# A change to a kernel

A Trainium2 kernel in raw Bass. Each change is traced through the code before it is run; then its result is given, and at the end why.

## The inputs

From the reference program:

~~~python
kernel_name = 'mk_recurrent_d1_jaxref_r8_b58ba0'
_drawn_inputs = setup_inputs
def setup_inputs(seed: int=0):
    np.random.seed(seed)
    _w = jnp.asarray
    def _L0_attn_setup():
        import jax, jax.numpy as jnp
        import numpy as np
        EMBED_DIM = 256
        NUM_HEADS = 32
        HEAD_DIM = EMBED_DIM // NUM_HEADS
        BATCH = 2
        SEQ_LEN = 256
        key = jax.random.key(seed)
        ks = jax.random.split(key, 5)
        scale = 1.0 / np.sqrt(EMBED_DIM)
        x = jax.random.normal(ks[0], (BATCH, SEQ_LEN, EMBED_DIM), dtype=jnp.float32)
        Wq = jax.random.normal(ks[1], (EMBED_DIM, EMBED_DIM), dtype=jnp.float32) * scale
        Wk = jax.random.normal(ks[2], (EMBED_DIM, EMBED_DIM), dtype=jnp.float32) * scale
        Wv = jax.random.normal(ks[3], (EMBED_DIM, EMBED_DIM), dtype=jnp.float32) * scale
        Wo = jax.random.normal(ks[4], (EMBED_DIM, EMBED_DIM), dtype=jnp.float32) * scale
        return {'x': x, 'Wq': Wq, 'Wk': Wk, 'Wv': Wv, 'Wo': Wo}
    _L0_attn_in = _L0_attn_setup()
    def _L0_ffn_setup():
        import jax, jax.numpy as jnp
        import numpy as np
        N_GROUP = 8
        TOPK_GROUP = 3
        TOP_K = 6
        ROUTED_SCALE = 1.0
        key = jax.random.key(seed)
        ks = jax.random.split(key, 8)
        B, S, H, I, E = (2, 256, 256, 128, 32)
        SI = 2 * I
        s = 0.02
        return {'hidden_states': jax.random.normal(ks[0], (B, S, H), jnp.float32), 'gate_weight': jax.random.normal(ks[1], (E, H), jnp.float32) * s, 'w1': jax.random.normal(ks[2], (E, I, H), jnp.float32) * s, 'w2': jax.random.normal(ks[3], (E, H, I), jnp.float32) * s, 'w3': jax.random.normal(ks[4], (E, I, H), jnp.float32) * s, 'sw1': jax.random.normal(ks[5], (SI, H), jnp.float32) * s, 'sw2': jax.random.normal(ks[6], (H, SI), jnp.float32) * s, 'sw3': jax.random.normal(ks[7], (SI, H), jnp.float32) * s}
    _L0_ffn_in = _L0_ffn_setup()
    _d = {'L0_attn_x': _L0_attn_in['x'], 'L0_attn_Wq': _L0_attn_in['Wq'], 'L0_attn_Wk': _L0_attn_in['Wk'], 'L0_attn_Wv': _L0_attn_in['Wv'], 'L0_attn_Wo': _L0_attn_in['Wo'], 'L0_ffn_gate_weight': _L0_ffn_in['gate_weight'], 'L0_ffn_w1': _L0_ffn_in['w1'], 'L0_ffn_w2': _L0_ffn_in['w2'], 'L0_ffn_w3': _L0_ffn_in['w3'], 'L0_ffn_sw1': _L0_ffn_in['sw1'], 'L0_ffn_sw2': _L0_ffn_in['sw2'], 'L0_ffn_sw3': _L0_ffn_in['sw3']}
    _x0 = _d['L0_attn_x']
    _d['L0_attn_x'] = jax.random.normal(jax.random.fold_in(jax.random.key(seed), 1), (8, 512, 256), dtype=_x0.dtype)
    del _x0
    return _d
def setup_inputs(seed=0):
    import zlib
    import numpy as np
    out = dict(_drawn_inputs(seed))
    spreads = {}
    factors = {'L0_attn_Wq': 7.196,
     'L0_attn_Wk': 7.267,
     'L0_attn_Wv': 7.167,
     'L0_attn_Wo': 7.189,
     'L0_ffn_gate_weight': 8.0,
     'L0_ffn_w1': 8.0,
     'L0_ffn_w2': 8.0,
     'L0_ffn_w3': 8.0,
     'L0_ffn_sw1': 7.606,
     'L0_ffn_sw2': 7.551,
     'L0_ffn_sw3': 7.53}
    for name, (base, spread) in spreads.items():
        noise = np.random.default_rng([zlib.crc32(name.encode()), seed]).standard_normal(out[name].shape)
        drawn = base * np.exp(spread * noise) if base else spread * noise
        out[name] = jnp.asarray(drawn.astype(out[name].dtype))
    for name, factor in factors.items():
        out[name] = (out[name] * factor).astype(out[name].dtype)
    return out
~~~

## The kernel

This version passes the check below. Parts that the changes do not touch are left out, as marked.

~~~python
from contextlib import ExitStack
import numpy as np
import concourse.bass as bass
from concourse import mybir
ALU = mybir.AluOpType
ACT = mybir.ActivationFunctionType
F32 = mybir.dt.float32
BF16 = mybir.dt.bfloat16
F16 = mybir.dt.float16
I32 = mybir.dt.int32
I16 = mybir.dt.int16
AX_X = mybir.AxisListType.X
P = 128
B, S, H = 8, 512, 256
T = B * S
TILES = T // P
TB = S // P
HC = H // P
E, I, SI = 32, 128, 256
GROUPS, TOP_GROUPS, TOP_K = 8, 3, 6
PER_GROUP = E // GROUPS
HEAD_DIM = 8
SCALE = 1.0 / float(np.sqrt(HEAD_DIM))
EPS = 1e-5
XN_RING = 3
BATCH_ROWS = TB * TOP_K
WEXP = HC * 2 * I + H
PART = 256
EB = E // B
HALF = EB // 2
X_UP, W_UP = 256.0, 64.0
PARTS = ((0, 0), (0, 1), (1, 0))
SHARED = ((0, 0), (1, 0), (0, 1))
SLOT_TILES = T * TOP_K // P + E
PAIRS, DEEP = SLOT_TILES // 2, 6
RING = 2 * DEEP
FIELDS, FIELD = 6, 5
WORDS = -(-SLOT_TILES // FIELDS)
GATHERS = TILES * TOP_K
GATHER_PAIRS = GATHERS // 2
GATH_RING = 16
BEHIND = 4 * DEEP + 2
SLOTS = SLOT_TILES * P
FIRST_PAGES = tuple(-(-((t + 1) * TOP_K + E - 1) // 4) * 4 for t in range(TB))
WARM = 28
# ... lines 46 to 49 left out
def in_steps(*stages):
    for s in range(min(-lead for _, lead, _ in stages), max(n - lead for _, lead, n in stages)):
        for stage, lead, n in stages:
            if 0 <= s + lead < n:
                stage(s + lead)
def gated_attention_moe(nc, x, wq, wk_, wvT, wo, gwT, wexp, sw13T, sw2T, out):
    with ExitStack() as ctx:
        def sb(name, shape, dt=F32):
            return ctx.enter_context(nc.sbuf_tensor(name, shape, dt))
        def sem(name):
            return ctx.enter_context(nc.semaphore(name))
        def sems(name, n):
            return [sem(f"{name}{i}") for i in range(n)]
        slots_d = nc.dram_tensor("slots_d", [SLOTS, H], F32).ap()
        ysh_d = nc.dram_tensor("ysh_d", [T, H], F32).ap()
        table_d = nc.dram_tensor("table_d", [2 * WORDS], I16).ap()
        x_b, ysh_b = (a.rearrange("(b t p) c -> b p t c", t=TB, p=P) for a in (x, ysh_d))
        x_t, ysh_t, out_t = (a.rearrange("(t p) c -> t p c", p=P) for a in (x, ysh_d, out))
# ... lines 68 to 70 left out
        early = sb("early", [P, 9632])
        def carve(n, dt=F32):
            places["at"] += n
            v = early[:, places["at"] - n:places["at"]]
            return v if dt == F32 else v.bitcast(dt)
        def chunks(v, c=HC):
            return v.rearrange("p (c n) -> p c n", c=c)
        xn = [chunks(carve(TB * H), TB) for _ in range(XN_RING)]
        xnT = [chunks(carve(HC * S)) for _ in range(2)]
        w_q, w_k, w_vT, w_o, sw2 = (chunks(carve(HC * H)) for _ in range(5))
        raw_at = (2 * TB * H, 2 * HC * S + XN_RING * TB * H + 5 * HC * H)
        raw_last = [early[:, at:at + HALF * WEXP].rearrange("p (e c) -> p e c", e=HALF) for at in raw_at]
        sw13_raw = w_all[:, (E - 2) * WEXP:(E - 2) * WEXP + 2 * HC * SI]
        sw13 = sb("sw13", [P, 2, 2, HC, SI], F16)
# ... lines 85 to 87 left out
        ident = sb("ident", [P, P])
        tri = sb("tri", [P, P], BF16)
        ones = sb("ones", [P, P], BF16)
        work = sb("work", [P, 9 * 512 + 1024])
        def part(at, n, c=None):
            return chunks(work[:, at:at + n], c) if c else work[:, at:at + n]
        g_s, a_s, p_s, r_s, m_s = (part(512 * k, 512, HC) for k in range(5))
        silu_s = [part(2560 + 512 * k, 512) for k in range(2)]
        hT_s = part(3584, 1024, HC)
        y_s = part(4608, 1024, TB)
        mx, nmx, rsum, rinv = (sb(n, [P, HC]) for n in ("mx", "nmx", "rsum", "rinv"))
        slot = part(0, RING * H, RING)
        at = RING * H
        xT = [part(at + 2 * H * k, 2 * H).bitcast(F16).rearrange("p (s h c n) -> p s h c n", s=2, h=2, c=HC)
              for k in range(2)]
        at += 4 * H
        silu_e, h_e = ([part(at + (2 * n + k) * 2 * I, 2 * I, 2) for k in range(2)] for n in range(2))
        at += 8 * I
        hT_e = [part(at + 2 * P * k, 2 * P).bitcast(F16).rearrange("p (s h n) -> p s h n", s=2, h=2) for k in range(2)]
        at += 4 * P
        assert at <= work.shape[1]
        gath = early[:, 0:GATH_RING * H].rearrange("p (k c) -> p k c", k=GATH_RING)
        at = raw_at[0] + HALF * WEXP
        w_packed = early[0:1, at:at + WORDS]
        assert at + WORDS <= GATH_RING * H <= XN_RING * TB * H + HC * S
        at = XN_RING * TB * H + HC * S
        y_e = early[:, at:at + RING * H].rearrange("p (k c) -> p k c", k=DEEP)
        at += RING * H
        x_l, ysh_l, g_l, o_l = ([early[:, at + (2 * n + k) * H:at + (2 * n + k + 1) * H] for k in range(2)] for n in range(4))
# ... lines 117 to 141 left out
        at = places["at"] - BATCH_ROWS * E - 5 * gfull - 7 * full
# ... lines 143 to 155 left out
        ps = ctx.enter_context(nc.psum_tensor("ps", [P, 8, 512], F32))
# ... lines 157 to 170 left out
        s_xn = sem("s_xn")
# ... lines 172 to 190 left out
        s_zero = sem("s_zero")
        s_first_pads = sems("s_first_pads", TB)
        s_pads = sems("s_pads", B)
        s_disp = sems("s_disp", XN_RING)
        s_g_ps, s_a_ps, s_s_ps, s_r_ps, s_m_ps = (sem(f"s_{n}_ps") for n in "gasrm")
        s_g, s_a, s_p, s_r, s_m = (sem(f"s_{n}") for n in "gaprm")
        s_ab_ps = sem("s_ab_ps")
# ... lines 198 to 206 left out
        s_ri = sem("s_ri")
        s_ysh = sems("s_ysh", 2)
        s_slot = sems("s_slot", DEEP)
        s_eT_ps, s_eab_ps, s_ehT_ps, s_ey_ps = (sem(n) for n in ("s_eT_ps", "s_eab_ps", "s_ehT_ps", "s_ey_ps"))
        s_eThi, s_eT, s_esilu, s_eh = (sem(n) for n in ("s_eThi", "s_eT", "s_esilu", "s_eh"))
        s_ehThi, s_ehT, s_ey = (sem(n) for n in ("s_ehThi", "s_ehT", "s_ey"))
        s_store = sems("s_store", DEEP)
        s_gath = sems("s_gath", GATH_RING)
        s_xl, s_yshl, s_out = (sems(n, 2) for n in ("s_xl", "s_yshl", "s_out"))
        s_acc, s_gate, s_sg, s_o = (sem(n) for n in ("s_acc", "s_gate", "s_sg", "s_o"))
        def turned_half(v, n):
            return v[:, :, 2 * n * P:(2 * n + 2) * P]
        def turned_psum(n):
            return chunks(ps[:, 2 + n, :])
        def count_bank(b):
            return 2 if b == 0 else 5
# ... lines 223 to 225 left out
        def raw_weights(b):
            return w_all[:, (b + 1) * (EB * WEXP):(b + 2) * (EB * WEXP)].rearrange("p (e c) -> p e c", e=EB)
        def rank_of(at):
            return at - at % TOP_K + TOP_K - 1 - at % TOP_K
        def up(p):
            return ps[:, 2 + p % 2, :].rearrange("p (h w n) -> p h w n", h=2, w=2)
        def rows_of(b):
            return s_all[:, b * TB * H:(b + 1) * TB * H]
        block = ctx.enter_context(nc.Block())
        ENG = mybir.EngineType
        @block.sync
        def _(sp):
            def load_x(b):
                sp.dma_start(rows_of(b).rearrange("p (t c) -> p t c", c=H), x_b[b]).then_inc(s_x[b], 16)
# ... lines 240 to 262 left out
                             pad[:].unsqueeze(1).to_broadcast([P, to - at, H])).then_inc(s_pads[b], 16)
                at = to
            sp.wait_ge(s_h, (B - 1) * HC + 1)
            sp.wait_ge(s_disp[2], 16 * BATCH_ROWS * 2)
            sp.wait_ge(s_at, 2 * (B - 1))
            for k in range(2):
                at = ((B - 1) * EB + k * HALF) * WEXP
# ... lines 270 to 272 left out
            with nc.allow_non_contiguous_dma(reason="a small table"):
                sp.dma_start(table_d.unsqueeze(1), table[0:2 * WORDS, :]).then_inc(s_table_d, 16)
            sp.wait_ge(s_table_d, 16)
            sp.dma_start(w_packed.bitcast(I16), table_d.unsqueeze(0)).then_inc(s_tables, 16)
            sp.wait_ge(s_tables, 16)
            for k, n in enumerate((3, 3, 2)):
                sp.wait_ge(s_disp[k], 16 * BATCH_ROWS * n)
            sp.wait_ge(s_at, 2 * B)
            for k in range(2):
                sp.wait_ge(s_ysh[k], 16 * (B // 2))
            sp.wait_ge(s_wlo, B * EB)
            def rows_of_pair(p):
                return slots_d[p * (2 * P):(p + 1) * (2 * P), :].rearrange("(h p) c -> p h c", p=P)
            def load_slots(p):
                k = p % DEEP
                if p >= DEEP:
                    sp.wait_ge(s_eT_ps, p - DEEP + 1)
                sp.dma_start(slot[:, 2 * k:2 * k + 2, :], rows_of_pair(p)).then_inc(s_slot[k], 16)
            def store_y(p):
                sp.wait_ge(s_ey, p + 1)
                sp.dma_start(rows_of_pair(p), y_e[:, p % DEEP, :].rearrange("p (h c) -> p h c", h=2)).then_inc(
                    s_store[p % DEEP], 16)
            def load_shared(q):
# ... lines 296 to 316 left out
        def _(pool):
            pool.memset(ident[:], 0.0).then_inc(s_const, 1)
            pool.memset(pad[:], 0.0).then_inc(s_const, 1)
            pool.memset(tri[:], 1.0).then_inc(s_const, 1)
            pool.memset(ones[:], 1.0).then_inc(s_const, 1)
            for r in (restart, restart4, restart8):
                pool.memset(r[:], 1.0).then_inc(s_const, 1)
            pool.iota(tile_i[:], pattern=[[P, 3]], base=0, channel_multiplier=3 * P).then_inc(s_const, 1)
            pool.wait_ge(s_const, 8)
            pool.affine_select(out=ident[:], in_=ident[:], compare_op=ALU.not_equal, fill=1.0,
                               base=0, pattern=[[-1, P]], channel_multiplier=1).then_inc(s_const, 1)
            pool.affine_select(out=tri[:], in_=tri[:], compare_op=ALU.is_gt, fill=0.0,
                               base=0, pattern=[[1, P]], channel_multiplier=-1).then_inc(s_const, 1)
            for r, n in ((restart, E), (restart4, TB), (restart8, GROUPS)):
                pool.memset(r[:].rearrange("p (t e) -> p t e", e=n)[:, :, 0:1], 0.0).then_inc(s_const, 1)
            def let_pass(b, n):
                nxt = b + 1 < B
                due = {4: (s_s_ps, b + 1), 8: (s_y_ps, 2 * b + 1), 10: (s_r_ps, b + 1), 12: (s_y_ps, 2 * b + 2),
                       14: (s_m_ps, b + 1), 18: (s_at_ps, 2 * b + 2)}
                if nxt:
                    due.update({2: (s_xt_ps, 2 * b + 4), 6: (s_lg_ps, b + 2), 16: (s_cnt, b + 2),
                                20: (s_ab_ps, HC * b + HC + 1), 22: (s_a_ps, b + 2)})
                if b == 0:
                    n -= 4
                if n in due:
                    pool.wait_ge(*due[n])
            for b in range(B):
                pool.wait_ge(s_xn, b * TB + TB)
                pool.wait_ge(s_slots, b + 1)
                if b >= 1:
                    pool.wait_ge(s_pads[b], 16)
                for t in range(TB):
                    if b == 0:
                        pool.wait_ge(s_first_pads[t], 16)
                    for k in range(TOP_K):
                        at = b * BATCH_ROWS + t * TOP_K + k
                        let_pass(b, t * TOP_K + k)
                        pool.indirect_dma_start(slots_d[:, :], bass.IndirectOffsetOnAxis(ap=slot_at[:, at:at + 1], axis=0),
                                                xn[b % XN_RING][:, t, :], None).then_inc(s_disp[b % XN_RING], 16)
            stored = 0
            for at in range(GATHERS):
                pages = at + E
                complete = min(-(-pages // 2), PAIRS)
                for pair in range(stored, complete):
                    pool.wait_ge(s_store[pair % DEEP], 16 * (pair // DEEP + 1))
                stored = complete
                if at >= GATH_RING:
                    pool.wait_ge(s_acc, at - GATH_RING + 1)
                ahead = at // 2 + 20
                if at % 2 == 0:
                    pool.wait_ge(s_eab_ps, min(ahead + 1, PAIRS))
                else:
                    pool.wait_ge(s_ehT_ps, min(ahead, PAIRS))
                pool.indirect_dma_start(gath[:, at % GATH_RING, :], None, slots_d[:, :],
                                        bass.IndirectOffsetOnAxis(ap=slot_at[:, rank_of(at):rank_of(at) + 1], axis=0),
                                        bounds_check=SLOTS - 1, oob_is_err=False).then_inc(s_gath[at % GATH_RING], 16)
        @block.scalar
        def _(act):
            act.dma_start(g_w[:], gwT.rearrange("(c p) n -> p c n", p=P)).then_inc(s_gw, 16)
            def root(b):
                act.wait_ge(s_var, b + 1)
                act.activation(std[:], var[:], ACT.Sqrt).then_inc(s_std, 1)
            def normal(b, n):
                act.wait_ge(s_rstd, b)
                if b >= XN_RING:
                    act.wait_ge(s_disp[b % XN_RING], 16 * BATCH_ROWS * (b // XN_RING))
                    act.wait_ge(s_g_ps, (b - XN_RING + 1) * HC)
                for t in (2 * n, 2 * n + 1):
                    act.activation(xn[b % XN_RING][:, t, :], rows_of(b)[:, t * H:(t + 1) * H], ACT.Identity,
                                   bias=shift[:, t:t + 1], scale=rstd[:, t:t + 1]).then_inc(s_xn, 1)
            def weights_of_rows(b):
                act.wait_ge(s_ri, b + 1)
                for c in range(HC):
                    act.activation(p_s[:, c, :], p_s[:, c, :], ACT.Copy, scale=rinv[:, c:c + 1]).then_inc(s_p, 1)
            def turned(b):
                for n in range(2):
                    act.wait_ge(s_xt_ps, b * 2 + n + 1)
                    act.activation(turned_half(xnT[b % 2], n), turned_psum(n), ACT.Copy).then_inc(s_xt, 1)
            def gate_scores(b):
                act.wait_ge(s_lg_ps, b + 1)
                if b >= 1:
                    act.wait_ge(s_shift, b)
                act.activation(logits, ps[:, 4, 0:full], ACT.Copy).then_inc(s_lg, 1)
                for n in range(2):
                    act.activation(turned_half(xnT16[:, 0], n), turned_psum(n), ACT.Copy, scale=X_UP).then_inc(s_xthi, 1)
                act.wait_ge(s_shift, b + 1)
                act.activation(expd, shifted, ACT.Exp).then_inc(s_exp, 1)
                if b + 1 < B:
                    root(b + 1)
# ... lines 406 to 410 left out
            def high_weights_last():
                act.wait_ge(s_wlast, 32)
                act.wait_ge(s_wlo, (B - 1) * EB)
                for k in range(2):
                    act.activation(weights_of(B - 1, 0)[:, k * HALF:(k + 1) * HALF], raw_last[k], ACT.Copy,
                                   scale=W_UP).then_inc(s_whi, 1)
            def gram(b):
                act.wait_ge(s_g_ps, b * HC + HC)
                act.activation(g_s, chunks(ps[:, 0, :]), ACT.Copy).then_inc(s_g, 1)
            def batch(b):
                last = b == B - 1
                if not last:
                    act.dma_start(w_all[:, (b + 1) * (EB * WEXP):(b + 2) * (EB * WEXP)],
                                  wexp[:, b * (EB * WEXP):(b + 1) * (EB * WEXP)]).then_inc(s_wexp, 16)
                act.wait_ge(s_a_ps, b + 1)
                act.activation(a_s, chunks(ps[:, 1, :]), ACT.Copy).then_inc(s_a, 1)
                for m in range(HC):
                    act.wait_ge(s_ab_ps, b * HC + m + 1)
                    act.activation(silu_s[m], ps[:, 4 + 2 * m, :], ACT.Silu, scale=1.0 / (X_UP * W_UP)).then_inc(s_silu, 1)
                if not last:
                    turned(b + 1)
                act.wait_ge(s_nmx, b + 1)
                for c in range(HC):
                    act.activation(p_s[:, c, :], ps[:, 0, c * H:(c + 1) * H], ACT.Exp, bias=nmx[:, c:c + 1],
                                   scale=SCALE, accum_out=rsum[:, c:c + 1]).then_inc(s_ex, 1)
                if not last:
                    gate_scores(b + 1)
                weights_of_rows(b)
                if last:
                    high_weights_last()
                for n in range(2):
                    if n == 0 and b == 0:
                        for t in range(TB):
                            act.wait_ge(s_first_pads[t], 16)
                    elif n == 0:
                        act.wait_ge(s_ysh[(b - 1) % 2], 16 * ((b - 1) // 2) + 16)
                    act.wait_ge(s_y_ps, b * 2 + n + 1)
                    act.activation(y_s[:, 2 * n:2 * n + 2, :],
                                   ps[:, 6 + n, :].rearrange("p (t c) -> p t c", c=H), ACT.Copy).then_inc(s_y, 1)
                    if n == 0:
                        act.wait_ge(s_r_ps, b + 1)
                        act.activation(r_s, chunks(ps[:, 1, :]), ACT.Copy).then_inc(s_r, 1)
                act.wait_ge(s_y, b * 2 + 2)
                act.dma_start(ysh_b[b], y_s).then_inc(s_ysh[b % 2], 16)
                if b + 2 < B:
                    normal(b + 2, 0)
                act.wait_ge(s_m_ps, b + 1)
                act.activation(m_s, chunks(ps[:, 1, :]), ACT.Copy).then_inc(s_m, 1)
                if b + 2 < B:
                    normal(b + 2, 1)
                if not last:
                    gram(b + 1)
                for n in range(2):
                    act.wait_ge(s_at_ps, b * 2 + n + 1)
                    act.activation(rows_of(b)[:, n * 2 * H:(n + 1) * 2 * H], ps[:, 2 + n, :], ACT.Copy).then_inc(s_at, 1)
                if not last:
                    high_weights(b)
# ... lines 468 to 470 left out
            root(0)
            act.wait_ge(s_sw_raw, 16)
            act.activation(sw13[:, 0].rearrange("p w c n -> p (w c n)"), sw13_raw, ACT.Copy, scale=W_UP).then_inc(s_swhi, 1)
            turned(0)
            act.activation(nmx[:, 0:1], pad[:, 0:1], ACT.Exp).then_inc(s_warm, 1)
            gate_scores(0)
            gram(0)
            for n in range(2):
                normal(1, n)
            for b in range(B):
                batch(b)
            def high_rows(p):
                if p >= 2:
                    act.wait_ge(s_eab_ps, p - 1)
                act.wait_ge(s_eT_ps, p + 1)
                act.activation(xT[p % 2][:, 0].rearrange("p h c n -> p (h c n)"), ps[:, 0, :], ACT.Copy,
                               scale=X_UP).then_inc(s_eThi, 1)
            def silu(p):
                if p >= 2:
                    act.wait_ge(s_eh, p - 1)
                act.wait_ge(s_eab_ps, p + 1)
                act.activation(silu_e[p % 2], up(p)[:, :, 0, :], ACT.Silu,
                               scale=1.0 / (X_UP * W_UP)).then_inc(s_esilu, 1)
            def gate(q):
                if q % 3 == 2:
                    t = q // 3
# ... lines 497 to 500 left out
            def turned_hidden(p):
                if p >= 2:
                    act.wait_ge(s_ey_ps, p - 1)
                act.wait_ge(s_ehT_ps, p + 1)
                act.activation(hT_e[p % 2][:, 0].rearrange("p h n -> p (h n)"), ps[:, 4 + p % 2, 0:2 * P],
                               ACT.Copy).then_inc(s_ehThi, 1)
            def evict(p):
                if p >= DEEP:
                    act.wait_ge(s_store[p % DEEP], p // DEEP * 16)
                act.wait_ge(s_ey_ps, p + 1)
                act.activation(y_e[:, p % DEEP, :], ps[:, 6 + p % 2, :], ACT.Copy).then_inc(s_ey, 1)
            in_steps((high_rows, 2, PAIRS), (silu, 1, PAIRS), (gate, -BEHIND, GATHER_PAIRS), (turned_hidden, 0, PAIRS),
                     (evict, -1, PAIRS))
        @block.tensor
        def _(pe):
            pe.wait_ge(s_const, 13)
            def turn(b):
                for n in range(2):
                    pe.wait_ge(s_xn, b * TB + 2 * n + 2)
                    if n == 0 and b >= 2:
                        pe.wait_ge(s_at, b * 2 - 2)
# ... lines 522 to 564 left out
            def gram(b, m):
                for t in range(TB):
                    mm = pe.matmul(ps[:, 0, m * H:(m + 1) * H], xn[b % XN_RING][:, t, m * P:(m + 1) * P],
                                   xn[b % XN_RING][:, t, :], start=(t == 0), stop=(t == TB - 1))
                mm.then_inc(s_g_ps, 1)
            def batch(b):
                last = b == B - 1
                pe.wait_ge(s_lg, b + 1)
                if b >= 1:
                    pe.wait_ge(s_pos, b + 1)
                pe.wait_ge(s_xtlo, b * 2 + 2)
                shared_up(0)
                if b == 0:
                    count(b)
                pe.wait_ge(s_g, b + 1)
                if b >= 1:
                    pe.wait_ge(s_m, b)
                product(1, g_s, w_k, s_a_ps)
                if b >= 1:
                    pe.wait_ge(s_y, b * 2)
                shared_up(1)
                if not last:
                    turn(b + 1)
                pe.wait_ge(s_a, b + 1)
                product(0, w_q, a_s, s_s_ps)
                if not last:
                    gate(b + 1)
                pe.wait_ge(s_h, b * HC + HC)
                half_by_tile(0, 6, hT_s, sw2, s_y_ps)
                pe.wait_ge(s_p, b * HC + HC)
                product(1, p_s, w_o, s_r_ps)
                half_by_tile(1, 6, hT_s, sw2, s_y_ps)
                pe.wait_ge(s_r, b + 1)
                product(1, w_vT, r_s, s_m_ps)
                if not last:
                    gram(b + 1, 0)
                    gram(b + 1, 1)
                    count(b + 1)
                pe.wait_ge(s_m, b + 1)
                if not last:
                    pe.wait_ge(s_xtlo, b * 2 + 4)
                else:
                    pe.wait_ge(s_at, b * 2)
                for n in range(2):
                    half_by_tile(n, 2, xnT[b % 2], m_s, s_at_ps)
# ... lines 610 to 626 left out
            def weights_at(tile):
                word, n = packed[tile // FIELDS], tile % FIELDS
                return ((word >> (16 * (n // 3) + FIELD * (n % 3))) & (E - 1)) * (2 * WEXP)
            def turn_rows(p):
                if p >= 1:
                    pe.wait_ge(s_eT, p)
                pe.wait_ge(s_slot[p % DEEP], p // DEEP * 16 + 16)
                for h in range(2):
                    for c in range(HC):
                        mm = pe.transpose(ps[:, 0, (h * HC + c) * P:(h * HC + c + 1) * P],
                                          slot[:, 2 * (p % DEEP) + h, c * P:(c + 1) * P], ident[:])
                mm.then_inc(s_eT_ps, 1)
            def hidden(p):
                pe.wait_ge(s_eT, p + 1)
                if p >= 2:
                    pe.wait_ge(s_eh, p - 1)
                for h in range(2):
                    at = weights_at(2 * p + h)
                    for k in range(HC):
                        for n, (x_low, w_low) in enumerate(SHARED):
                            mm = pe.matmul(ps[:, 2 + p % 2, h * 2 * I:(h + 1) * 2 * I], xT[p % 2][:, x_low, h, k, :],
                                           w16[:, bass.ds(at + (w_low * WEXP + k * 2 * I), 2 * I)],
                                           start=(n == 0 and k == 0), stop=(n == 2 and k == HC - 1))
                mm.then_inc(s_eab_ps, 1)
            def turn_hidden(p):
                pe.wait_ge(s_eh, p + 1)
                if p >= 2:
                    pe.wait_ge(s_ehT, p - 1)
# ... lines 655 to 657 left out
            def expert_out(p):
# ... lines 659 to 661 left out
                for h in range(2):
                    at = weights_at(2 * p + h)
                    for n, (h_low, w_low) in enumerate(SHARED):
                        mm = pe.matmul(ps[:, 6 + p % 2, h * H:(h + 1) * H], hT_e[p % 2][:, h_low, h, :],
                                       w16[:, bass.ds(at + (w_low * WEXP + HC * 2 * I), H)],
                                       start=(n == 0), stop=(n == 2))
                mm.then_inc(s_ey_ps, 1)
            in_steps((turn_hidden, 0, PAIRS), (expert_out, -1, PAIRS), (turn_rows, 3, PAIRS), (hidden, 2, PAIRS))
        @block.vector
        def _(dve):
            links = {"n": 0}
            def then(ins):
                links["n"] += 1
                ins.then_inc(s_chain, 1)
                dve.wait_ge(s_chain, links["n"])
            def spread_of(b):
# ... lines 678 to 687 left out
            def spread_root(b):
                dve.wait_ge(s_std, b + 1)
                then(dve.reciprocal(rough[:], std[:]))
                then(dve.tensor_tensor(newt[:], rough[:], rough[:], ALU.mult))
                then(dve.tensor_tensor(newt[:], newt[:], var[:], ALU.mult))
                then(dve.tensor_scalar(newt[:], newt[:], -0.5, 1.5, ALU.mult, ALU.add))
                then(dve.tensor_tensor(rstd[:], rough[:], newt[:], ALU.mult))
            def normal(b):
                for t in range(TB):
                    dve.tensor_scalar(xn[b][:, t, :], rows_of(b)[:, t * H:(t + 1) * H],
                                      mv[:, t, 0:1], rstd[:, t:t + 1], ALU.subtract, ALU.mult).then_inc(s_xn, 1)
            def moved_mean():
                dve.scalar_tensor_tensor(shift[:], mv[:, :, 0], -1.0, rstd[:], ALU.mult, ALU.mult).then_inc(s_rstd, 1)
            def by(v, n):
                return v.rearrange("p (t e) -> p t e", e=n)
            def spread(v, n):
                return v.unsqueeze(2).to_broadcast([P, v.shape[1], n])
            def every_tile(v):
                return v.unsqueeze(1).to_broadcast([P, TB, E])
# ... lines 707 to 718 left out
            def route(b):
                dve.wait_ge(s_lg, b + 1)
                then(dve.tensor_reduce(row1[:], by(logits, E), AX_X, ALU.max))
                dve.tensor_tensor(by(shifted, E), by(logits, E), spread(row1[:], E), ALU.subtract).then_inc(s_shift, 1)
                for n in range(2):
                    dve.wait_ge(s_xthi, b * 2 + n + 1)
                    dve.scalar_tensor_tensor(turned_half(xnT16[:, 1], n), turned_psum(n), X_UP, turned_half(xnT16[:, 0], n),
                                             ALU.mult, ALU.subtract).then_inc(s_xtlo, 1)
                dve.wait_ge(s_exp, b + 1)
                then(dve.tensor_reduce(row2[:], by(expd, E), AX_X, ALU.add))
                then(dve.reciprocal(row3[:], row2[:]))
                then(dve.tensor_tensor(by(scores, E), by(expd, E), spread(row3[:], E), ALU.mult))
                then(dve.tensor_reduce(gs, scores.rearrange("p (n g) -> p n g", g=PER_GROUP), AX_X, ALU.max))
                choose(gs, GROUPS, TOP_GROUPS, ggt, geq, gpref, gsel, restart8[:])
                then(dve.tensor_tensor(masked.rearrange("p (n g) -> p n g", g=PER_GROUP),
                                       scores.rearrange("p (n g) -> p n g", g=PER_GROUP),
                                       gsel.unsqueeze(2).to_broadcast([P, gfull, PER_GROUP]), ALU.mult))
                choose(masked, E, TOP_K, gt, eq, pref, sel, restart[:])
                dve.tensor_copy(sel16[:], sel).then_inc(s_sel, 1)
            def place(b):
                def by_expert(v):
                    return v.rearrange("p (e t) -> p e t", t=TB)
                def by_tile(v):
                    return v.rearrange("p (e t) -> p t e", t=TB)
# ... lines 743 to 779 left out
                then(ins)
                dve.tensor_scalar(slot_at[:, b * BATCH_ROWS:(b + 1) * BATCH_ROWS].rearrange("p (t k) -> p t k", k=TOP_K),
                                  top8[:, :, 0:TOP_K], -1.0, None, ALU.add).then_inc(s_slots, 1)
            def weigh(b):
                to = wk[:, b * BATCH_ROWS:(b + 1) * BATCH_ROWS]
                ranked = by_rank.rearrange("p (t k e) -> p t k e", t=TB, k=TOP_K)
                def every_rank(v):
                    return by(v, E).unsqueeze(2).to_broadcast([P, TB, TOP_K, E])
                for t in range(0, TB, 2):
                    dve.tensor_tensor(ranked[:, t:t + 2], every_rank(pos)[:, t:t + 2],
                                      top8[:, t:t + 2, 0:TOP_K].unsqueeze(3).to_broadcast([P, 2, TOP_K, E]), ALU.is_equal)
                then(dve.tensor_tensor(wts, masked, sel, ALU.mult))
                dve.tensor_reduce(row1[:], by(wts, E), AX_X, ALU.add)
                dve.tensor_tensor(ranked[:, 0:2], ranked[:, 0:2], every_rank(wts)[:, 0:2], ALU.mult)
                then(dve.tensor_tensor(ranked[:, 2:4], ranked[:, 2:4], every_rank(wts)[:, 2:4], ALU.mult))
                then(dve.tensor_scalar(row2[:], row1[:], 1e-20, W_UP, ALU.add, ALU.mult))
                dve.reciprocal(row3[:], row2[:])
                then(dve.tensor_reduce(to, by(by_rank, E), AX_X, ALU.add))
                then(dve.tensor_tensor(by(to, TOP_K), by(to, TOP_K), spread(row3[:], TOP_K), ALU.mult))
# ... lines 799 to 812 left out
            def hidden(b, m):
                dve.wait_ge(s_silu, b * HC + m + 1)
                dve.scalar_tensor_tensor(hT_s[:, m, :], ps[:, 5 + 2 * m, :], 1.0 / (X_UP * W_UP), silu_s[m],
                                         ALU.mult, ALU.mult).then_inc(s_h, 1)
# ... lines 817 to 822 left out
            def low_weights(b):
                dve.wait_ge(s_whi, b + 1)
                for e in range(EB):
                    low_part(weights_of(b, 1)[:, e], raw_weights(b)[:, e], weights_of(b, 0)[:, e])
            def low_weights_last():
                for k in range(2):
                    dve.wait_ge(s_whi, B + k)
                    for e in range(HALF):
                        low_part(weights_of(B - 1, 1)[:, k * HALF + e], raw_last[k][:, e],
                                 weights_of(B - 1, 0)[:, k * HALF + e])
            def batch(b):
                hidden(b, 0)
                hidden(b, 1)
                dve.wait_ge(s_s_ps, b + 1)
                dve.tensor_reduce(mx[:], chunks(ps[:, 0, :]), AX_X, ALU.max).then_inc(s_mx, 1)
                dve.wait_ge(s_mx, b + 1)
                dve.tensor_scalar(nmx[:], mx[:], -SCALE, None, ALU.mult).then_inc(s_nmx, 1)
                if b == 0:
                    weigh(0)
                if b + 2 < B:
                    spread_of(b + 2)
                dve.wait_ge(s_ex, b * HC + HC)
                dve.reciprocal(rinv[:], rsum[:]).then_inc(s_ri, 1)
                if b == B - 1:
                    low_weights(b - 1)
                    page_table()
                    low_weights_last()
                    return
                route(b + 1)
                if b >= 1:
                    low_weights(b - 1)
                if b + 2 < B:
                    spread_root(b + 2)
                    moved_mean()
                place(b + 1)
                weigh(b + 1)
            dve.memset(y_s, 0.0).then_inc(s_zero, 1)
            spread_of(0)
            spread_root(0)
            normal(0)
            dve.wait_ge(s_swhi, 1)
            dve.scalar_tensor_tensor(sw13[:, 1].rearrange("p w c n -> p (w c n)"), sw13_raw, W_UP,
                                     sw13[:, 0].rearrange("p w c n -> p (w c n)"), ALU.mult, ALU.subtract).then_inc(s_swlo, 1)
            spread_of(1)
            dve.wait_ge(s_const, 13)
# ... lines 868 to 870 left out
                dve.memset(v[:, :, 0:1], 0.0)
            dve.memset(steps[:, 0:1], 0.0)
            route(0)
            spread_root(1)
            moved_mean()
            place(0)
            for b in range(B):
                batch(b)
            def sums(q):
                t, k = q // 3, q // 3 % 2
                if q % 3 == 0:
# ... lines 882 to 892 left out
            def finish(t):
                k = t % 2
                dve.wait_ge(s_gate, t + 1)
                dve.tensor_tensor(g_l[k], g_l[k], s_all[:, t * H:(t + 1) * H], ALU.mult).then_inc(s_sg, 1)
                dve.wait_ge(s_sg, t + 1)
                dve.wait_ge(s_xl[k], 16 * (t // 2) + 16)
                if t >= 2:
                    dve.wait_ge(s_out[k], 16 * (t // 2))
                dve.tensor_tensor(o_l[k], g_l[k], x_l[k], ALU.add).then_inc(s_o, 1)
            def low_rows(p):
                dve.wait_ge(s_eThi, p + 1)
                dve.scalar_tensor_tensor(xT[p % 2][:, 1].rearrange("p h c n -> p (h c n)"), ps[:, 0, :], X_UP,
                                         xT[p % 2][:, 0].rearrange("p h c n -> p (h c n)"),
                                         ALU.mult, ALU.subtract).then_inc(s_eT, 1)
            def hidden_rows(p):
                dve.wait_ge(s_esilu, p + 1)
                if p >= 2:
                    dve.wait_ge(s_ehT_ps, p - 1)
                dve.scalar_tensor_tensor(h_e[p % 2], up(p)[:, :, 1, :], 1.0 / (X_UP * W_UP),
                                         silu_e[p % 2], ALU.mult, ALU.mult).then_inc(s_eh, 1)
            def low_hidden(p):
                dve.wait_ge(s_ehThi, p + 1)
                dve.tensor_tensor(hT_e[p % 2][:, 1].rearrange("p h n -> p (h n)"), ps[:, 4 + p % 2, 0:2 * P],
                                  hT_e[p % 2][:, 0].rearrange("p h n -> p (h n)"), ALU.subtract).then_inc(s_ehT, 1)
            in_steps((sums, -BEHIND, GATHER_PAIRS), (low_rows, 2, PAIRS), (hidden_rows, 1, PAIRS), (low_hidden, 0, PAIRS))
            finish(TILES - 1)
def kernel(L0_attn_x, L0_attn_Wq, L0_attn_Wk, L0_attn_Wv, L0_attn_Wo, L0_ffn_gate_weight, L0_ffn_w1, L0_ffn_w2,
           L0_ffn_w3, L0_ffn_sw1, L0_ffn_sw2, L0_ffn_sw3):
    import concourse.bacc as bacc
    from concourse.bass_utils import run_bass_kernel_spmd as run
    def lay(a):
        return np.ascontiguousarray(a)
    a = {
        "x": lay(np.asarray(L0_attn_x).reshape(T, H)),
        "wq": lay(np.asarray(L0_attn_Wq)),
        "wk": lay(np.asarray(L0_attn_Wk)),
        "wvT": lay(np.asarray(L0_attn_Wv).T),
        "wo": lay(np.asarray(L0_attn_Wo)),
        "gwT": lay(np.asarray(L0_ffn_gate_weight).T),
    }
    w13 = np.stack([np.asarray(L0_ffn_w1), np.asarray(L0_ffn_w3)])
    w13 = w13.reshape(2, E, I, HC, P).transpose(4, 1, 3, 0, 2).reshape(P, E, HC * 2 * I)
    w2 = np.asarray(L0_ffn_w2).transpose(2, 0, 1)
    a["wexp"] = lay(np.concatenate([w13, w2], axis=2).reshape(P, E * WEXP))
    a["sw13T"] = lay(np.stack([np.asarray(L0_ffn_sw1).T, np.asarray(L0_ffn_sw3).T]))
    a["sw2T"] = lay(np.asarray(L0_ffn_sw2).T)
    nc = bacc.Bacc("TRN2", target_bir_lowering=False, num_devices=1)
    aps = [nc.dram_tensor(f"in_{n}", v.shape, mybir.dt.from_np(v.dtype), kind="ExternalInput").ap() for n, v in a.items()]
    out = nc.dram_tensor("out", (T, H), F32, kind="ExternalOutput").ap()
    gated_attention_moe(nc, *aps, out)
    r = run(nc, [{f"in_{n}": v for n, v in a.items()}], core_ids=[0])
    return r.results[0]["out"].reshape(B, S, H)
~~~

## The check

Each version is built for the chip and then run in the instruction-level simulator with its race detector on. The run must end, and the outputs must be finite and agree with the reference within bounds. A version can fail by a data race, a semaphore race, a deadlock, NaN or inf, wrong values, a read of memory that it has not written, or a refusal by the build. The simulator fills memory that was never written with NaN and refuses most reads of bytes that still belong to an earlier tile.

## Change 1, to the kernel above

~~~diff
--- before.py
+++ after.py
@@ -22,7 +22,7 @@
 HEAD_DIM = 8
 SCALE = 1.0 / float(np.sqrt(HEAD_DIM))
 EPS = 1e-5
-XN_RING = 3
+XN_RING = 2
 BATCH_ROWS = TB * TOP_K
 WEXP = HC * 2 * I + H
 PART = 256
@@ -61,6 +61,7 @@
         def sems(name, n):
             return [sem(f"{name}{i}") for i in range(n)]
         slots_d = nc.dram_tensor("slots_d", [SLOTS, H], F32).ap()
+        slots16_d = slots_d.bitcast(F16)
         ysh_d = nc.dram_tensor("ysh_d", [T, H], F32).ap()
         table_d = nc.dram_tensor("table_d", [2 * WORDS], I16).ap()
         x_b, ysh_b = (a.rearrange("(b t p) c -> b p t c", t=TB, p=P) for a in (x, ysh_d))
@@ -75,10 +76,11 @@
             return v if dt == F32 else v.bitcast(dt)
         def chunks(v, c=HC):
             return v.rearrange("p (c n) -> p c n", c=c)
-        xn = [chunks(carve(TB * H), TB) for _ in range(XN_RING)]
+        split_0 = carve(TB * H)
+        xn = [chunks(carve(TB * H), TB) for _ in range(XN_RING)][::-1]
         xnT = [chunks(carve(HC * S)) for _ in range(2)]
         w_q, w_k, w_vT, w_o, sw2 = (chunks(carve(HC * H)) for _ in range(5))
-        raw_at = (2 * TB * H, 2 * HC * S + XN_RING * TB * H + 5 * HC * H)
+        raw_at = (XN_RING * TB * H, 2 * HC * S + (1 + XN_RING) * TB * H + 5 * HC * H)
         raw_last = [early[:, at:at + HALF * WEXP].rearrange("p (e c) -> p e c", e=HALF) for at in raw_at]
         sw13_raw = w_all[:, (E - 2) * WEXP:(E - 2) * WEXP + 2 * HC * SI]
         sw13 = sb("sw13", [P, 2, 2, HC, SI], F16)
@@ -91,16 +93,16 @@
         work = sb("work", [P, 9 * 512 + 1024])
         def part(at, n, c=None):
             return chunks(work[:, at:at + n], c) if c else work[:, at:at + n]
-        g_s, a_s, p_s, r_s, m_s = (part(512 * k, 512, HC) for k in range(5))
-        silu_s = [part(2560 + 512 * k, 512) for k in range(2)]
-        hT_s = part(3584, 1024, HC)
-        y_s = part(4608, 1024, TB)
+        g_s, a_s, p_s = (part(512 * k, 512, HC) for k in range(3))
+        r_s, m_s = a_s, p_s
+        silu_s = [part(1536 + 512 * k, 512) for k in range(2)]
+        hT_s = part(2560, 1024, HC)
+        y_s = part(3584, 1024, TB)
+        split = [v.rearrange("p (t c) -> p t c", t=TB) for v in (split_0, part(4608, 1024))]
+        split16 = [v.bitcast(F16).rearrange("p (t s c) -> p t s c", t=TB, s=2) for v in (split_0, part(4608, 1024))]
         mx, nmx, rsum, rinv = (sb(n, [P, HC]) for n in ("mx", "nmx", "rsum", "rinv"))
-        slot = part(0, RING * H, RING)
+        xT = part(0, RING * H).bitcast(F16).rearrange("p (k c n) -> p k c n", k=DEEP, c=2 * HC)
         at = RING * H
-        xT = [part(at + 2 * H * k, 2 * H).bitcast(F16).rearrange("p (s h c n) -> p s h c n", s=2, h=2, c=HC)
-              for k in range(2)]
-        at += 4 * H
         silu_e, h_e = ([part(at + (2 * n + k) * 2 * I, 2 * I, 2) for k in range(2)] for n in range(2))
         at += 8 * I
         hT_e = [part(at + 2 * P * k, 2 * P).bitcast(F16).rearrange("p (s h n) -> p s h n", s=2, h=2) for k in range(2)]
@@ -109,8 +111,8 @@
         gath = early[:, 0:GATH_RING * H].rearrange("p (k c) -> p k c", k=GATH_RING)
         at = raw_at[0] + HALF * WEXP
         w_packed = early[0:1, at:at + WORDS]
-        assert at + WORDS <= GATH_RING * H <= XN_RING * TB * H + HC * S
-        at = XN_RING * TB * H + HC * S
+        assert at + WORDS <= GATH_RING * H <= (1 + XN_RING) * TB * H + HC * S
+        at = (1 + XN_RING) * TB * H + HC * S
         y_e = early[:, at:at + RING * H].rearrange("p (k c) -> p k c", k=DEEP)
         at += RING * H
         x_l, ysh_l, g_l, o_l = ([early[:, at + (2 * n + k) * H:at + (2 * n + k + 1) * H] for k in range(2)] for n in range(4))
@@ -191,6 +193,7 @@
         s_zero = sem("s_zero")
         s_first_pads = sems("s_first_pads", TB)
         s_pads = sems("s_pads", B)
+        s_split_hi, s_split = sem("s_split_hi"), sem("s_split")
         s_disp = sems("s_disp", XN_RING)
         s_g_ps, s_a_ps, s_s_ps, s_r_ps, s_m_ps = (sem(f"s_{n}_ps") for n in "gasrm")
         s_g, s_a, s_p, s_r, s_m = (sem(f"s_{n}") for n in "gaprm")
@@ -207,8 +210,8 @@
         s_ri = sem("s_ri")
         s_ysh = sems("s_ysh", 2)
         s_slot = sems("s_slot", DEEP)
-        s_eT_ps, s_eab_ps, s_ehT_ps, s_ey_ps = (sem(n) for n in ("s_eT_ps", "s_eab_ps", "s_ehT_ps", "s_ey_ps"))
-        s_eThi, s_eT, s_esilu, s_eh = (sem(n) for n in ("s_eThi", "s_eT", "s_esilu", "s_eh"))
+        s_eab_ps, s_ehT_ps, s_ey_ps = (sem(n) for n in ("s_eab_ps", "s_ehT_ps", "s_ey_ps"))
+        s_esilu, s_eh = (sem(n) for n in ("s_esilu", "s_eh"))
         s_ehThi, s_ehT, s_ey = (sem(n) for n in ("s_ehThi", "s_ehT", "s_ey"))
         s_store = sems("s_store", DEEP)
         s_gath = sems("s_gath", GATH_RING)
@@ -263,7 +266,8 @@
                              pad[:].unsqueeze(1).to_broadcast([P, to - at, H])).then_inc(s_pads[b], 16)
                 at = to
             sp.wait_ge(s_h, (B - 1) * HC + 1)
-            sp.wait_ge(s_disp[2], 16 * BATCH_ROWS * 2)
+            sp.wait_ge(s_split, B - 1)
+            sp.wait_ge(s_g_ps, (B - 1) * HC)
             sp.wait_ge(s_at, 2 * (B - 1))
             for k in range(2):
                 at = ((B - 1) * EB + k * HALF) * WEXP
@@ -275,8 +279,8 @@
             sp.wait_ge(s_table_d, 16)
             sp.dma_start(w_packed.bitcast(I16), table_d.unsqueeze(0)).then_inc(s_tables, 16)
             sp.wait_ge(s_tables, 16)
-            for k, n in enumerate((3, 3, 2)):
-                sp.wait_ge(s_disp[k], 16 * BATCH_ROWS * n)
+            for k in range(XN_RING):
+                sp.wait_ge(s_disp[k], 16 * BATCH_ROWS * (B // XN_RING))
             sp.wait_ge(s_at, 2 * B)
             for k in range(2):
                 sp.wait_ge(s_ysh[k], 16 * (B // 2))
@@ -286,8 +290,8 @@
             def load_slots(p):
                 k = p % DEEP
                 if p >= DEEP:
-                    sp.wait_ge(s_eT_ps, p - DEEP + 1)
-                sp.dma_start(slot[:, 2 * k:2 * k + 2, :], rows_of_pair(p)).then_inc(s_slot[k], 16)
+                    sp.wait_ge(s_eab_ps, p - DEEP + 1)
+                sp.dma_start_transpose(xT[:, k], slots16_d[p * (2 * P):(p + 1) * (2 * P), :]).then_inc(s_slot[k], 16)
             def store_y(p):
                 sp.wait_ge(s_ey, p + 1)
                 sp.dma_start(rows_of_pair(p), y_e[:, p % DEEP, :].rearrange("p (h c) -> p h c", h=2)).then_inc(
@@ -341,7 +345,7 @@
                 if n in due:
                     pool.wait_ge(*due[n])
             for b in range(B):
-                pool.wait_ge(s_xn, b * TB + TB)
+                pool.wait_ge(s_split, b + 1)
                 pool.wait_ge(s_slots, b + 1)
                 if b >= 1:
                     pool.wait_ge(s_pads[b], 16)
@@ -352,7 +356,7 @@
                         at = b * BATCH_ROWS + t * TOP_K + k
                         let_pass(b, t * TOP_K + k)
                         pool.indirect_dma_start(slots_d[:, :], bass.IndirectOffsetOnAxis(ap=slot_at[:, at:at + 1], axis=0),
-                                                xn[b % XN_RING][:, t, :], None).then_inc(s_disp[b % XN_RING], 16)
+                                                split[b % XN_RING][:, t, :], None).then_inc(s_disp[b % XN_RING], 16)
             stored = 0
             for at in range(GATHERS):
                 pages = at + E
@@ -379,7 +383,7 @@
             def normal(b, n):
                 act.wait_ge(s_rstd, b)
                 if b >= XN_RING:
-                    act.wait_ge(s_disp[b % XN_RING], 16 * BATCH_ROWS * (b // XN_RING))
+                    act.wait_ge(s_split, b - XN_RING + 1)
                     act.wait_ge(s_g_ps, (b - XN_RING + 1) * HC)
                 for t in (2 * n, 2 * n + 1):
                     act.activation(xn[b % XN_RING][:, t, :], rows_of(b)[:, t * H:(t + 1) * H], ACT.Identity,
@@ -388,6 +392,11 @@
                 act.wait_ge(s_ri, b + 1)
                 for c in range(HC):
                     act.activation(p_s[:, c, :], p_s[:, c, :], ACT.Copy, scale=rinv[:, c:c + 1]).then_inc(s_p, 1)
+            def split_high(b):
+                act.wait_ge(s_xn, b * TB + TB)
+                if b >= XN_RING:
+                    act.wait_ge(s_disp[b % XN_RING], 16 * BATCH_ROWS * (b // XN_RING))
+                act.activation(split16[b % XN_RING][:, :, 0, :], xn[b % XN_RING], ACT.Copy, scale=X_UP).then_inc(s_split_hi, 1)
             def turned(b):
                 for n in range(2):
                     act.wait_ge(s_xt_ps, b * 2 + n + 1)
@@ -436,6 +445,8 @@
                 if not last:
                     gate_scores(b + 1)
                 weights_of_rows(b)
+                if not last:
+                    split_high(b + 1)
                 if last:
                     high_weights_last()
                 for n in range(2):
@@ -474,17 +485,12 @@
             turned(0)
             act.activation(nmx[:, 0:1], pad[:, 0:1], ACT.Exp).then_inc(s_warm, 1)
             gate_scores(0)
+            split_high(0)
             gram(0)
             for n in range(2):
                 normal(1, n)
             for b in range(B):
                 batch(b)
-            def high_rows(p):
-                if p >= 2:
-                    act.wait_ge(s_eab_ps, p - 1)
-                act.wait_ge(s_eT_ps, p + 1)
-                act.activation(xT[p % 2][:, 0].rearrange("p h c n -> p (h c n)"), ps[:, 0, :], ACT.Copy,
-                               scale=X_UP).then_inc(s_eThi, 1)
             def silu(p):
                 if p >= 2:
                     act.wait_ge(s_eh, p - 1)
@@ -509,7 +515,7 @@
                     act.wait_ge(s_store[p % DEEP], p // DEEP * 16)
                 act.wait_ge(s_ey_ps, p + 1)
                 act.activation(y_e[:, p % DEEP, :], ps[:, 6 + p % 2, :], ACT.Copy).then_inc(s_ey, 1)
-            in_steps((high_rows, 2, PAIRS), (silu, 1, PAIRS), (gate, -BEHIND, GATHER_PAIRS), (turned_hidden, 0, PAIRS),
+            in_steps((silu, 1, PAIRS), (gate, -BEHIND, GATHER_PAIRS), (turned_hidden, 0, PAIRS),
                      (evict, -1, PAIRS))
         @block.tensor
         def _(pe):
@@ -627,24 +633,15 @@
             def weights_at(tile):
                 word, n = packed[tile // FIELDS], tile % FIELDS
                 return ((word >> (16 * (n // 3) + FIELD * (n % 3))) & (E - 1)) * (2 * WEXP)
-            def turn_rows(p):
-                if p >= 1:
-                    pe.wait_ge(s_eT, p)
+            def hidden(p):
                 pe.wait_ge(s_slot[p % DEEP], p // DEEP * 16 + 16)
-                for h in range(2):
-                    for c in range(HC):
-                        mm = pe.transpose(ps[:, 0, (h * HC + c) * P:(h * HC + c + 1) * P],
-                                          slot[:, 2 * (p % DEEP) + h, c * P:(c + 1) * P], ident[:])
-                mm.then_inc(s_eT_ps, 1)
-            def hidden(p):
-                pe.wait_ge(s_eT, p + 1)
                 if p >= 2:
                     pe.wait_ge(s_eh, p - 1)
                 for h in range(2):
                     at = weights_at(2 * p + h)
                     for k in range(HC):
                         for n, (x_low, w_low) in enumerate(SHARED):
-                            mm = pe.matmul(ps[:, 2 + p % 2, h * 2 * I:(h + 1) * 2 * I], xT[p % 2][:, x_low, h, k, :],
+                            mm = pe.matmul(ps[:, 2 + p % 2, h * 2 * I:(h + 1) * 2 * I], xT[:, p % DEEP, x_low * HC + k, h * P:(h + 1) * P],
                                            w16[:, bass.ds(at + (w_low * WEXP + k * 2 * I), 2 * I)],
                                            start=(n == 0 and k == 0), stop=(n == 2 and k == HC - 1))
                 mm.then_inc(s_eab_ps, 1)
@@ -666,7 +663,7 @@
                                        w16[:, bass.ds(at + (w_low * WEXP + HC * 2 * I), H)],
                                        start=(n == 0), stop=(n == 2))
                 mm.then_inc(s_ey_ps, 1)
-            in_steps((turn_hidden, 0, PAIRS), (expert_out, -1, PAIRS), (turn_rows, 3, PAIRS), (hidden, 2, PAIRS))
+            in_steps((turn_hidden, 0, PAIRS), (expert_out, -1, PAIRS), (hidden, 2, PAIRS))
         @block.vector
         def _(dve):
             links = {"n": 0}
@@ -780,6 +777,12 @@
                 then(ins)
                 dve.tensor_scalar(slot_at[:, b * BATCH_ROWS:(b + 1) * BATCH_ROWS].rearrange("p (t k) -> p t k", k=TOP_K),
                                   top8[:, :, 0:TOP_K], -1.0, None, ALU.add).then_inc(s_slots, 1)
+            def split_low(b):
+                dve.wait_ge(s_split_hi, b + 1)
+                for t in range(TB):
+                    ins = dve.scalar_tensor_tensor(split16[b % XN_RING][:, t, 1, :], xn[b % XN_RING][:, t], X_UP,
+                                                   split16[b % XN_RING][:, t, 0, :], ALU.mult, ALU.subtract)
+                ins.then_inc(s_split, 1)
             def weigh(b):
                 to = wk[:, b * BATCH_ROWS:(b + 1) * BATCH_ROWS]
                 ranked = by_rank.rearrange("p (t k e) -> p t k e", t=TB, k=TOP_K)
@@ -849,6 +852,7 @@
                     low_weights_last()
                     return
                 route(b + 1)
+                split_low(b + 1)
                 if b >= 1:
                     low_weights(b - 1)
                 if b + 2 < B:
@@ -871,6 +875,7 @@
                 dve.memset(v[:, :, 0:1], 0.0)
             dve.memset(steps[:, 0:1], 0.0)
             route(0)
+            split_low(0)
             spread_root(1)
             moved_mean()
             place(0)
@@ -899,11 +904,6 @@
                 if t >= 2:
                     dve.wait_ge(s_out[k], 16 * (t // 2))
                 dve.tensor_tensor(o_l[k], g_l[k], x_l[k], ALU.add).then_inc(s_o, 1)
-            def low_rows(p):
-                dve.wait_ge(s_eThi, p + 1)
-                dve.scalar_tensor_tensor(xT[p % 2][:, 1].rearrange("p h c n -> p (h c n)"), ps[:, 0, :], X_UP,
-                                         xT[p % 2][:, 0].rearrange("p h c n -> p (h c n)"),
-                                         ALU.mult, ALU.subtract).then_inc(s_eT, 1)
             def hidden_rows(p):
                 dve.wait_ge(s_esilu, p + 1)
                 if p >= 2:
@@ -914,7 +914,7 @@
                 dve.wait_ge(s_ehThi, p + 1)
                 dve.tensor_tensor(hT_e[p % 2][:, 1].rearrange("p h n -> p (h n)"), ps[:, 4 + p % 2, 0:2 * P],
                                   hT_e[p % 2][:, 0].rearrange("p h n -> p (h n)"), ALU.subtract).then_inc(s_ehT, 1)
-            in_steps((sums, -BEHIND, GATHER_PAIRS), (low_rows, 2, PAIRS), (hidden_rows, 1, PAIRS), (low_hidden, 0, PAIRS))
+            in_steps((sums, -BEHIND, GATHER_PAIRS), (hidden_rows, 1, PAIRS), (low_hidden, 0, PAIRS))
             finish(TILES - 1)
 def kernel(L0_attn_x, L0_attn_Wq, L0_attn_Wk, L0_attn_Wv, L0_attn_Wo, L0_ffn_gate_weight, L0_ffn_w1, L0_ffn_w2,
            L0_ffn_w3, L0_ffn_sw1, L0_ffn_sw2, L0_ffn_sw3):
~~~

### Trace

1. The diff in order.
 - `XN_RING` goes from 3 to 2, which also shrinks `s_disp`.
 - `slots16_d` is an F16 view of `slots_d`.
 - `early`: `split_0` is added, `xn` is two blocks in reverse, and `raw_at` is rewritten.
 - `work`: `r_s = a_s` and `m_s = p_s`. `silu_s`, `hT_s` and `y_s` move. `split` and `split16` are added. `slot` is dropped and `xT` becomes a six-deep ring.
 - The assert and the `y_e` offset are rewritten.
 - Semaphores: `s_split_hi` and `s_split` come. `s_eT_ps`, `s_eThi` and `s_eT` go.
 - SP: new waits before the raw weights and before the expert phase. `load_slots` now transposes by DMA.
 - Pool: waits on `s_split` and scatters `split`.
 - ACT: `split_high` is added and `high_rows` removed.
 - PE: `turn_rows` is removed and `hidden` waits on `s_slot`.
 - DVE: `split_low` is added and `low_rows` removed.

2. Layout of `early`, in fp32 words: `split_0` is 0..1024, `xn[1]` is 1024..2048, `xn[0]` is 2048..3072 and `xnT[0]` is 3072..4096. The carved total is unchanged. `raw_at` is (2048, 2048+3072+2560=7680), the old pair. `w_packed` starts at 2048+1536=3584; 3584+38 <= 4096 <= 4096 satisfies the assert. `y_e` still starts at 4096.

3. Layout of `work`: g, a and p occupy 0..1536, silu 1536..2560, hT 2560..3584, y 3584..4608 and `split[1]` 4608..5632. The tensor has exactly 5632 words. In the expert phase `xT` is 0..3072 (6144 halves = 6·4·256), silu_e/h_e 3072..4096 and hT_e 4096..4608. Nothing there touches `split[1]`.

4. Does `r_s = a_s` clobber a live operand? PE reads `a_s` in `product(0, w_q, a_s, s_s_ps)`, and ACT writes `r_s` only after `s_r_ps >= b+1`, raised by a later matmul. The Trainium skill's TensorE page says matmuls complete in program order. The next `a_s` follows ACT's `s_m_ps` wait, after `r_s` was read.

5. Does `m_s = p_s` do so? `m_s` is written after `s_m_ps >= b+1`, past the `p_s` reader that raises `s_r_ps`. The next Exp into `p_s` comes after ACT waited for `s_at_ps >= 2b+2`, the readers of `m_s`. Both aliases are ordered.

6. Can `xn` be overwritten early with only two buffers? `normal(2)` waits `s_split >= 1` and `s_g_ps >= 2`; `normal(5)` waits 4 and 8; `normal(7)` waits 6 and 12. These cover `split_high` and `split_low` of batch b-2, the Gram matmuls, and the earlier PE transposes. Pool no longer reads `xn`, so dropping the dispatch wait there exposes nothing.

7. Can `split` be overwritten while being scattered? `split_high(2)` waits `s_disp[0] >= 384`, all 24 scatters of batch 0; `split_high(7)` waits `s_disp[1] >= 1152`, batches 1, 3 and 5. Batch b's own scatters require `s_split >= b+1`, so they cannot fill that count early. DVE writes after `s_split_hi`, ordered behind ACT's wait. Pool waits for the last of four DVE writes on its ordered queue, and the high half is covered through the same chain.

8. Could that dispatch wait close a cycle? In ACT batch b, `split_high(b+1)` needs batch b-1 dispatched. For b=4, Pool batch 3 waits at most for `s_m_ps 4`, `s_at_ps 8`, `s_xt_ps 10`, `s_lg_ps 5`, `s_cnt 5`, `s_ab_ps 9` and `s_a_ps 5`. ACT has already passed the a and first ab values of batch 4, and the others need only earlier work. For b=1, Pool's shift by four drops keys 20 and 22. The body of `count` and SP's pad waits are left out. The old `normal(b+2)` had the same batch-(b-1) requirement a little later, which does not settle those unseen waits.

9. DVE's side: `split_low(b+1)` follows `route(b+1)`, whose `s_shift` is the last thing ACT needs from it before `split_high(b+1)`. At the start, `split_high(0)` needs `s_xn 4`, raised by DVE `normal(0)`; `split_low(0)` then precedes `moved_mean`, for which ACT waits only later in `normal(1)`. No cycle appears.

10. Raw weights over `xn[0]` and half of `xnT[0]`: the last user of `xn[0]` is batch 6. SP waits `s_split >= 7`, `s_g_ps >= 14` and `s_at >= 14`, covering ACT/DVE, PE, and `xnT[0]` for batch 6. Batch 7 uses `xn[1]` and `xnT[1]`. The second raw region is unchanged, and `s_h >= 15` remains.

11. Entry to the expert phase: each `s_disp` must reach 16·24·4=1536, all eight batches. SP also waits for `s_at`, `s_ysh` and `s_wlo`. Every use of `gath`, `xT` and silu_e follows a first slot load, so the reused `y_s` and `hT_s` bytes are free.

12. Does the bit layout survive the scatter? Each row has 256 high halves, then 256 low ones. Source and target of the scatter are both F32, so nothing casts. Zero pads stay zero as F16. The transpose reads [256 rows, 512 halves] into [128, 4, 256]: column chunk c gives `xT[:, k, c, :]`. Chunks 0..1 are high and 2..3 low, matching `x_low * HC + k`; rows `h*P:(h+1)*P` match the page. The arithmetic, `X_UP*x` rounded and then subtracted, is the old split.

13. Is the transpose legal? The Trainium skill's DMA page demands HWDGE, an SBUF destination, 2-byte elements, a partition multiple of 16 and 32-byte alignment. SP, F16, 256 rows and 2048-byte ring steps meet that. The page warns of two transposing streams; all shown transposes issue from SP, and the Pool gathers do not transpose. Acceptance of this three-dimensional destination by the builder is not printed.

14. `xT` ring reuse: load 6 waits `s_eab_ps >= 1`, load 50 waits 45 and load 111 waits 106, each after `hidden` of the old pair. PE waits `s_slot` 16, 144 and 304 for those loads. One load at a time uses each semaphore.

15. Lost waits with `turn_rows`: `hidden(0)` writes bank 2 after `s_slot`, and SP had waited `s_at >= 16`. Bank 2+p%2 keeps `s_eh >= p-1`. Bank 0 has no expert-phase user left. Store p follows `s_ey`, hence `hidden(p)` and the completed load.

16. Is the later release a deadlock? Load p now needs `hidden(p-6)`, at PE step p-8, instead of `turn_rows(p-6)` at p-9. `hidden` needs no newer load than its own. SP's exact step list is left out, but the shift is one PE step and the printed chains run backwards only.

17. Weighing: no printed fault stands. The riskiest new access is the DMA transpose into `xT`, closed by `sp.wait_ge(s_eab_ps, p - DEEP + 1)` and PE's `s_slot` wait. Residual risk lies in how the builder takes the transpose and in the unseen SP waits. The forecast is a pass.

Verdict before the run: it passes the check (chance of passing: 81 in 100).

### Result

The version passed the check.

## Why change 1 passed

A near version read memory that it had not written, or went out of bounds:

~~~text
RuntimeError: Attempt to read data for sbuf tensor early (id: 8) accessed memory that's partially uninitialized
~~~

From that version to this one:

~~~diff
--- before.py
+++ after.py
@@ -483,8 +483,8 @@
             act.wait_ge(s_sw_raw, 16)
             act.activation(sw13[:, 0].rearrange("p w c n -> p (w c n)"), sw13_raw, ACT.Copy, scale=W_UP).then_inc(s_swhi, 1)
-            split_high(0)
             turned(0)
             act.activation(nmx[:, 0:1], pad[:, 0:1], ACT.Exp).then_inc(s_warm, 1)
             gate_scores(0)
+            split_high(0)
             gram(0)
             for n in range(2):
@@ -876,4 +876,5 @@
             dve.memset(steps[:, 0:1], 0.0)
             route(0)
+            split_low(0)
             spread_root(1)
             moved_mean()
~~~

The version holds because each scattered row is complete before Pool reads it. `split[0]` is `split_0`, inside `early`: `split_high(0)` fills the high halves and `split_low(0)` the low ones. Then `ins.then_inc(s_split, 1)` meets Pool's `pool.wait_ge(s_split, b + 1)`.

The near version lacks `split_low(0)` after `route(0)`. Its first `s_split` increment therefore comes from `split_low(1)` in DVE `batch(0)`, which writes `split[1]` in `work`. That satisfies Pool's wait for 1, and batch 0's scatters read `split[0]` with only its high halves written. This fits "sbuf tensor early ... partially uninitialized". The message names no instruction, so these scatters are the likely reader.

The count would also have ended at 7, short of the 8 that Pool's batch 7 needs; that later stall is not run. The moved `split_high(0)` does not account for the message: its input waits on `s_xn >= 4` from `normal(0)` in either place.

The deciding rule is the check's refusal of a read of unwritten memory plus the code's bare count, which records how many splits finished and not which buffer.

On a chip. No chip run of this version is shown, and a pass in the simulator leaves that open.

The trace in hindsight. The forecast was right. Steps 7 and 9 decided it: `s_split >= b+1` guards the scatter, and `split_low(0)` stands before `moved_mean`. Step 7 did not spell out that the count names no buffer.

Step 14 is false: "PE waits `s_slot` 16, 144 and 304 for those loads". For load 6, `p // DEEP * 16 + 16` gives 32; 16 belongs to load 0. The values for loads 50 and 111 are right, and the ordering stands.

Steps 8 and 16 leaned on left-out lines: `count`, SP's pad waits and SP's step list. The result settles both deadlock doubts in the simulator, and step 13's doubt whether the builder takes the transpose's destination.

To carry over. When a two-stage write is added to a buffer ring guarded by one counting semaphore, check that both stages are issued for the first batch outside the loop, since the next batch's increment can satisfy the first wait while the other buffer is half written.
